# A change to a kernel

A Trainium2 kernel in Tile for eight cores. Each change is traced through the code before it is run; then its result is given, and at the end why.

## The inputs

From the reference program:

~~~python
kernel_name = 'mk_macaron_d2_jaxref_r8_098385'
~~~

The reference program's inputs, by name, type and shape, before any split over the cores:

~~~text
L0_attn_Z_in: bfloat16 [4, 256, 256]
L0_attn_A_l: bfloat16 [32, 32]
L0_attn_r_l: bfloat16 [1]
L0_attn_B_l: bfloat16 [32, 32]
L0_attn_C_l: bfloat16 [32, 32]
L0_ffn_rn_pre1: bfloat16 [256]
L0_ffn_rn_pre2: bfloat16 [256]
L0_ffn_rn_post1: bfloat16 [256]
L0_ffn_rn_post2: bfloat16 [256]
L0_ffn_rn_post: bfloat16 [256]
L0_ffn_w_gate: bfloat16 [256, 1024]
L0_ffn_w_up: bfloat16 [256, 1024]
L0_ffn_w_down: bfloat16 [1024, 256]
L0_ffn_router_w: bfloat16 [256, 8]
L0_ffn_router_scale: bfloat16 [256]
L0_ffn_per_expert_scale: bfloat16 [8]
L0_ffn_we_gate: bfloat16 [8, 256, 128]
L0_ffn_we_up: bfloat16 [8, 256, 128]
L0_ffn_we_down: bfloat16 [8, 128, 256]
L1_attn_w_dkv: bfloat16 [128, 256]
L1_attn_w_q: bfloat16 [256, 256]
L1_attn_w_uk: bfloat16 [256, 128]
L1_attn_w_uv: bfloat16 [256, 128]
L1_attn_w_o: bfloat16 [256, 256]
L1_ffn_wg: bfloat16 [256, 8]
L1_ffn_w1: bfloat16 [8, 128, 256]
L1_ffn_w2: bfloat16 [8, 256, 128]
~~~

## The kernel

This version passes the check below. Lines that stand in the diff are not repeated here, as marked.

~~~python
import numpy as np
from concourse import mybir
import concourse.bass as bass
from concourse.libnrt import (
    PhysicalAddress,
    get_dma_mask_from_physical,
    logical_to_physical_core_id,
)
BF = mybir.dt.bfloat16
FH = mybir.dt.float16
F32 = mybir.dt.float32
ALU = mybir.AluOpType
# ... lines 13 to 19 stand in the diff
    phys = logical_to_physical_core_id(target, arm.node_id_4)
    pa = PhysicalAddress.from_phys(phys, node_id=arm.node_id_4)
    mask = get_dma_mask_from_physical(arm.pa.phys, pa.phys)
    return dict(pid=pa.pnc, routing_id=pa.rid, dma_engine_mask=mask), bin(mask).count("1")
def kernel(tc, ins, outs):
    nc = tc.nc
    V, S, G, PE = nc.vector, nc.scalar, nc.gpsimd, nc.tensor
    out = outs[0]
    groups = [list(range(8))]
    pcol = np.zeros((8, 128, 4), np.float32)
    for k in range(8):
        half = k % 2
        pcol[k, :, 0] = 1.0
        if half == 0:
            pcol[k, :32, 0] = 0.0
        pcol[k, :, 1] = 1.0 - half
        pcol[k, :, 2] = half
    pcol_d = nc.inline_tensor(pcol, name="pcol_d")
    crow = np.zeros((8, 3, 3, 512), np.float16)
    t = np.tile(np.arange(128), 4)
    for k in range(8):
        crow[k, 0, 0] = -t / 16.0
        crow[k, 1, 0] = 1.0
        crow[k, 0, 1] = 1.0
        crow[k, 1, 1] = t / 16.0
        crow[k, 2, 1] = 1.0
        crow[k, 0, 2] = 1.0
        crow[k, 1, 2] = (t - 128) / 16.0 if k % 2 else NEG
        crow[k, 2, 2] = 1.0
    crow_d = nc.inline_tensor(crow, name="crow_d")
    csel = np.zeros((3, 128), np.float16)
    for i in range(4):
        for r in range(3):
            csel[r, 32 * i + 16 + r] = 1.0
    csel_d = nc.inline_tensor(csel, name="csel_d")
    ident_d = nc.inline_tensor(np.eye(128, dtype=np.float16), name="ident_d")
# ... lines 56 to 72 stand in the diff
        eu = W.tile([128, 8, 2, 128], BF, name="eu")
# ... lines 74 to 161 stand in the diff
                PE.transpose(yp[:, j, :], yv[:, j, :], ident[:])
# ... lines 163 to 176 stand in the diff
            V.tensor_scalar(out=hb[:], in0=top[:, 0:1], scalar1=top[:, 1:2], scalar2=-0.5, op0=ALU.add, op1=ALU.mult)
            th = ST.tile([128, 8], F32, name="th")
            S.activation(out=th[:], in_=lg[:], func=ACT.Tanh, bias=hb[:], scale=1.0)
            mk = ST.tile([128, 8], F32, name="mk")
# ... lines 181 to 199 stand in the diff
                    PE.matmul(pa[:, i, :], lhsT=aff[:, 4 * b + i:4 * b + i + 1].to_broadcast([128, 128]), rhs=ident[:],
# ... lines 201 to 225 stand in the diff
            rd = rms(pd[:], "d")
            t1 = A.tile([128, 256], F32, name="t1")
            V.scalar_tensor_tensor(out=t1[:], in0=pd[:], scalar=rd[:], in1=post[:, 0, :], op0=ALU.mult, op1=ALU.mult)
            pm = ps([128, 256])
            for i in range(8):
                PE.matmul(pm[:], lhsT=hm[:, i, :], rhs=ed[:, i, :], start=(i == 0), stop=(i == 7))
# ... lines 232 to 350 stand in the diff
            xt = A.tile([128, 2, 128], FH, name="xt")
            V.tensor_copy(out=xt[:], in_=xp[:])
            lg = ps([128, 8])
            for c in range(2):
                PE.matmul(lg[:], lhsT=xt[:, c, :], rhs=wgr[:, c, :], start=(c == 0), stop=(c == 1))
            top = ST.tile([128, 8], F32, name="top")
# ... lines 357 to 374 stand in the diff
                          start=(e == 0), stop=(e == 7))
            V.scalar_tensor_tensor(out=xo.rearrange("t (p j) -> t j p", j=2), in0=po[:], scalar=rh[:],
# ... lines 377 to 386 stand in the diff
        zt = A.tile([128, 2, 128], FH, name="xt")
        V.tensor_copy(out=zt[:], in_=xp[:])
# ... lines 389 to 470 stand in the diff
        aot = A.tile([128, 2, 128], FH, name="aot")
        V.tensor_copy(out=aot[:], in_=aop[:])
        op_ = ps([128, 256])
        for c in range(2):
# ... lines 475 to 480 stand in the diff
        with tc.collective(replica_groups=groups, shared_outs=[every[:]], sems=1, stream="out") as cc:
            inc = cc.remote_dma_broadcast_einops(every[:], fin[:], remote_sem=cc.sems[0], repeat="R p f -> S p R f")
            cc.wait_inc(cc.sems[0], inc, acquire=[every[:]])
        nc.sync.dma_start(out=out.rearrange("a (h p) d -> p (a h) d", p=128), in_=every[:])
~~~

## The check

Each version is built for the chip and then run in the instruction-level simulator with its race detector on. The run must end, and the outputs must be finite and agree with the reference within bounds. A version can fail by a data race, a semaphore race, a deadlock, NaN or inf, wrong values, a read of memory that it has not written, or a refusal by the build. The simulator fills memory that was never written with NaN and refuses most reads of bytes that still belong to an earlier tile. Tile gives a tile its slot at its first write; tiles of one tag take their slots in the order in which the code first writes them, while other ready work may be reordered; a deadlock over slots is found when the kernel is built. The race detector takes semaphore waits and drains, with what follows from them, as order. Queue order serves between TensorE's matmuls and transposes, except in the row-tile case below; on another engine it does not order a compute instruction's write after an earlier compute instruction's read, whatever the distance. It also counts as data races, when nothing orders them, two engines on one PSUM bank and 32-partition quadrant, reads included; two matmuls from different row tiles of one tiling mode into one bank and quadrant; and two Pool instructions in which different Q7 cores both read or both write the same 16 partitions, the cores being counted from each operand's start partition. A wait on an engine's compute instruction covers its earlier compute instructions. Most reads of SBUF or PSUM bytes last written under another tensor's name are refused, padding included.

## Change 1, to the kernel above

~~~diff
--- before.py
+++ after.py
@@ -13,7 +13,9 @@
 ACT = mybir.ActivationFunctionType
 AX = mybir.AxisListType
 POOL = mybir.EngineType.Pool
+ENG = {mybir.EngineType.PE, mybir.EngineType.Activation, mybir.EngineType.DVE, mybir.EngineType.Pool}
 NEG = -30000.0
+RT = (1.0 + 1e-6) ** -0.5
 def input_shard_spec():
     return {"L0_attn_Z_in": (("core_a", "core_b"), "hbm", None)}
 def _route(arm, target):
@@ -56,17 +58,16 @@
     qi, ki = np.meshgrid(np.arange(128), np.arange(128), indexing="ij")
     mq = np.where(ki <= qi, 0.0, NEG).astype(np.float16)
     mask_d = nc.inline_tensor(np.stack([np.tile(mq, (1, 4)), np.tile(mq.T, (1, 4))], 1), name="mask_d")
-    pid = nc.sync.partition_id()
     with (
         tc.sbuf_pool(name="w", bufs=1) as W,
         tc.sbuf_pool(name="a", bufs=2) as A,
         tc.sbuf_pool(name="st", bufs=2) as ST,
         tc.psum_pool(name="ps", bufs=8) as PS,
+        tc.manual_schedule(engines=ENG),
     ):
         def ps(shape, dtype=F32):
             return PS.tile(shape, dtype, tag="ps", name="ps")
         xb = W.tile([128, 256], BF, name="xb")
-        nc.sync.dma_start(out=xb[:], in_=ins["L0_attn_Z_in"].rearrange("a s d -> (a s) d"))
         wg = W.tile([128, 2, 1024], BF, name="wg")
         wu = W.tile([128, 2, 1024], BF, name="wu")
         eg = W.tile([128, 8, 2, 128], BF, name="eg")
@@ -74,88 +75,98 @@
         wd = W.tile([128, 8, 256], BF, name="wd")
         ed = W.tile([128, 8, 256], BF, name="ed")
         ident = W.tile([128, 128], FH, name="ident")
-        nc.sync.dma_start(out=ident[:], in_=ident_d[:])
         rn = W.tile([128, 3, 2], BF, name="rn")
-        for i, k in enumerate(("rn_pre1", "rn_pre2", "router_scale")):
-            nc.scalar.dma_start(out=rn[:, i, :], in_=ins["L0_ffn_" + k].rearrange("(p j) -> p j", j=2))
         rwb = W.tile([128, 2, 8], BF, name="rwb")
-        nc.scalar.dma_start(out=rwb[:], in_=ins["L0_ffn_router_w"].rearrange("(p j) e -> p j e", j=2))
-        nc.sync.dma_start(out=wg[:], in_=ins["L0_ffn_w_gate"].rearrange("(p j) n -> p j n", j=2))
-        nc.scalar.dma_start(out=wu[:], in_=ins["L0_ffn_w_up"].rearrange("(p j) n -> p j n", j=2))
-        nc.sync.dma_start(out=eg[:], in_=ins["L0_ffn_we_gate"].rearrange("e (p j) m -> p e j m", j=2))
-        nc.scalar.dma_start(out=eu[:], in_=ins["L0_ffn_we_up"].rearrange("e (p j) m -> p e j m", j=2))
-        nc.sync.dma_start(out=wd[:], in_=ins["L0_ffn_w_down"].rearrange("(c p) n -> p c n", p=128))
-        nc.scalar.dma_start(out=ed[:], in_=ins["L0_ffn_we_down"].rearrange("e m h -> m e h"))
         pesb = W.tile([128, 8], BF, name="pesb")
-        G.dma_start(out=pesb[:], in_=ins["L0_ffn_per_expert_scale"][:].partition_broadcast(128))
         post = W.tile([128, 3, 256], BF, name="post")
+        pc = W.tile([128, 4], F32, name="pc")
+        abc = W.tile([32, 3, 32], BF, name="abc")
+        rl = W.tile([128, 1], BF, name="rl")
+        w1n = W.tile([128, 8, 256], BF, name="w1n")
+        w2n = W.tile([128, 8, 2, 128], BF, name="w2n")
+        wgr = W.tile([128, 2, 8], BF, name="wgr")
+        wqn = W.tile([128, 2, 256], BF, name="wqn")
+        won = W.tile([128, 2, 256], BF, name="won")
+        wdkvn = W.tile([128, 256], BF, name="wdkvn")
+        wukn = W.tile([128, 2, 128], BF, name="wukn")
+        wuvn = W.tile([128, 2, 128], BF, name="wuvn")
+        crow_t = W.tile([3, 3, 512], FH, name="crow_t")
+        csel_t = W.tile([3, 128], FH, name="csel_t")
+        maskt = W.tile([128, 2, 512], FH, name="maskt")
+        def vec(k):
+            return ins["L0_ffn_" + k].rearrange("(p j) -> p j", j=2)
+        dma, dma2 = nc.sync.dma_start, nc.scalar.dma_start
+        dma(out=xb[:], in_=ins["L0_attn_Z_in"].rearrange("a s d -> (a s) d"))
+        dma2(out=ident[:], in_=ident_d[:])
+        dma2(out=rn[:, 0, :], in_=vec("rn_pre1"))
+        dma(out=wg[:], in_=ins["L0_ffn_w_gate"].rearrange("(p j) n -> p j n", j=2))
+        dma2(out=rn[:, 1, :], in_=vec("rn_pre2"))
+        dma2(out=rn[:, 2, :], in_=vec("router_scale"))
+        dma2(out=rwb[:], in_=ins["L0_ffn_router_w"].rearrange("(p j) e -> p j e", j=2))
+        dma(out=wu[:], in_=ins["L0_ffn_w_up"].rearrange("(p j) n -> p j n", j=2))
+        dma(out=pesb[:], in_=ins["L0_ffn_per_expert_scale"][:].partition_broadcast(128))
+        dma(out=eg[:], in_=ins["L0_ffn_we_gate"].rearrange("e (p j) m -> p e j m", j=2))
+        dma(out=eu[:], in_=ins["L0_ffn_we_up"].rearrange("e (p j) m -> p e j m", j=2))
+        dma(out=wd[:], in_=ins["L0_ffn_w_down"].rearrange("(c p) n -> p c n", p=128))
+        dma(out=ed[:], in_=ins["L0_ffn_we_down"].rearrange("e m h -> m e h"))
         for i, k in enumerate(("rn_post1", "rn_post2", "rn_post")):
-            G.dma_start(out=post[:, i, :], in_=ins["L0_ffn_" + k][:].partition_broadcast(128))
-        pc = W.tile([128, 4], F32, name="pc")
-        nc.sync.dma_start(out=pc[:], in_=pcol_d[bass.ds(pid, 1), :, :].rearrange("o p c -> (o p) c"))
-        abc = W.tile([32, 3, 32], BF, name="abc")
+            dma(out=post[:, i, :], in_=ins["L0_ffn_" + k][:].partition_broadcast(128))
         for i, k in enumerate(("A_l", "B_l", "C_l")):
-            G.dma_start(out=abc[:, i, :], in_=ins["L0_attn_" + k][:, :])
-        rl = W.tile([128, 1], BF, name="rl")
-        G.dma_start(out=rl[:], in_=ins["L0_attn_r_l"][:].partition_broadcast(128))
-        w1n = W.tile([128, 8, 256], BF, name="w1n")
-        nc.sync.dma_start(out=w1n[:], in_=ins["L1_ffn_w1"].rearrange("e h d -> h e d"))
-        w2n = W.tile([128, 8, 2, 128], BF, name="w2n")
-        nc.scalar.dma_start(out=w2n[:], in_=ins["L1_ffn_w2"].rearrange("e (p j) h -> p e j h", j=2))
-        wgr = W.tile([128, 2, 8], BF, name="wgr")
-        nc.sync.dma_start(out=wgr[:], in_=ins["L1_ffn_wg"].rearrange("(c p) e -> p c e", p=128))
-        wqn = W.tile([128, 2, 256], BF, name="wqn")
-        nc.sync.dma_start(out=wqn[:], in_=ins["L1_attn_w_q"].rearrange("(c p) d -> p c d", p=128))
-        won = W.tile([128, 2, 256], BF, name="won")
-        nc.scalar.dma_start(out=won[:], in_=ins["L1_attn_w_o"].rearrange("(c p) d -> p c d", p=128))
-        wdkvn = W.tile([128, 256], BF, name="wdkvn")
-        nc.sync.dma_start(out=wdkvn[:], in_=ins["L1_attn_w_dkv"][:, :])
-        wukn = W.tile([128, 2, 128], BF, name="wukn")
-        nc.scalar.dma_start(out=wukn[:], in_=ins["L1_attn_w_uk"].rearrange("(c p) k -> p c k", p=128))
-        wuvn = W.tile([128, 2, 128], BF, name="wuvn")
-        nc.sync.dma_start(out=wuvn[:], in_=ins["L1_attn_w_uv"].rearrange("(c p) k -> p c k", p=128))
-        crow_t = W.tile([3, 3, 512], FH, name="crow_t")
-        nc.sync.dma_start(out=crow_t[:], in_=crow_d[bass.ds(pid, 1), :, :, :].rearrange("o r s t -> (o r) s t"))
-        csel_t = W.tile([3, 128], FH, name="csel_t")
-        nc.scalar.dma_start(out=csel_t[:], in_=csel_d[:])
-        maskt = W.tile([128, 2, 512], FH, name="maskt")
-        nc.scalar.dma_start(out=maskt[:], in_=mask_d[:])
+            dma(out=abc[:, i, :], in_=ins["L0_attn_" + k][:, :])
+        dma(out=rl[:], in_=ins["L0_attn_r_l"][:].partition_broadcast(128))
+        pid = nc.sync.partition_id()
+        dma(out=pc[:], in_=pcol_d[bass.ds(pid, 1), :, :].rearrange("o p c -> (o p) c"))
+        dma(out=w1n[:], in_=ins["L1_ffn_w1"].rearrange("e h d -> h e d"))
+        dma(out=w2n[:], in_=ins["L1_ffn_w2"].rearrange("e (p j) h -> p e j h", j=2))
+        dma(out=wqn[:], in_=ins["L1_attn_w_q"].rearrange("(c p) d -> p c d", p=128))
+        dma(out=won[:], in_=ins["L1_attn_w_o"].rearrange("(c p) d -> p c d", p=128))
+        dma(out=wdkvn[:], in_=ins["L1_attn_w_dkv"][:, :])
+        dma(out=wukn[:], in_=ins["L1_attn_w_uk"].rearrange("(c p) k -> p c k", p=128))
+        dma(out=wuvn[:], in_=ins["L1_attn_w_uv"].rearrange("(c p) k -> p c k", p=128))
+        dma(out=wgr[:], in_=ins["L1_ffn_wg"].rearrange("(c p) e -> p c e", p=128))
+        dma(out=crow_t[:], in_=crow_d[bass.ds(pid, 1), :, :, :].rearrange("o r s t -> (o r) s t"))
+        dma(out=csel_t[:], in_=csel_d[:])
+        dma(out=maskt[:], in_=mask_d[:])
+        fz = W.tile([128, 512], BF, name="fz")
+        V.memset(fz[:], 0.0)
         cpow = W.tile([128, 2], F32, name="cpow")
         G.memset(cpow[:], -0.5)
-        identb = W.tile([128, 128], BF, name="identb")
-        V.tensor_copy(out=identb[:], in_=ident[:])
+        dummy = W.tile([128, 2], F32, name="dummy")
+        S.activation(out=dummy[:, 0:1], in_=fz[:, 0:1], func=ACT.Gelu_apprx_tanh)
+        def fill(n, cols=512):
+            if n:
+                p = ps([128, 512])
+                for _ in range(n):
+                    PE.matmul(p[:, 0:cols], lhsT=fz[:, 0:128], rhs=fz[:, 0:cols], start=True, stop=True)
+        fill(9)
         rnf = W.tile([128, 3, 2], F32, name="rnf")
-        V.tensor_copy(out=rnf[:], in_=rn[:])
         rwf = W.tile([128, 2, 8], F32, name="rwf")
         rwh = W.tile([128, 2, 2, 8], FH, name="rwh")
-        for j in range(2):
-            V.tensor_scalar(out=rwf[:, j, :], in0=rwb[:, j, :], scalar1=rnf[:, 2, j:j + 1], scalar2=0.0625,
-                            op0=ALU.mult, op1=ALU.mult)
-        V.tensor_copy(out=rwh[:, 0], in_=rwf[:])
-        V.tensor_tensor(out=rwh[:, 1], in0=rwf[:], in1=rwh[:, 0], op=ALU.subtract)
         pesh = W.tile([128, 8], F32, name="pesh")
-        V.tensor_scalar(out=pesh[:], in0=pesb[:], scalar1=0.5, scalar2=None, op0=ALU.mult)
         posth = W.tile([128, 256], F32, name="posth")
-        G.tensor_scalar(out=posth[:], in0=post[:, 2, :], scalar1=0.5, scalar2=None, op0=ALU.mult)
-        def rsq(o, i, n=1):
-            G.tensor_tensor(out=o, in0=i, in1=cpow[:, 0:n], op=ALU.pow)
+        def rsq(i, eps, name):
+            o = ST.tile([128, 1], F32, name=name)
+            G.tensor_scalar(out=o[:], in0=i, scalar1=eps, scalar2=-0.5, op0=ALU.add, op1=ALU.pow)
+            return o
         def stats(x):
             s6 = ST.tile([128, 6], F32, name="s6")
             V.bn_stats(out=s6[:], in_=x)
             mv = ST.tile([128, 2], F32, name="mv")
             V.bn_aggr(out=mv[:], in_=s6[:])
             return mv
-        def layernorm_scale(mv, scale, bias):
-            u = ST.tile([128, 1], F32, name="u")
-            V.tensor_scalar(out=u[:], in0=mv[:, 1:2], scalar1=scale, scalar2=bias, op0=ALU.mult, op1=ALU.add)
-            rs = ST.tile([128, 1], F32, name="rs")
-            rsq(rs[:], u[:])
-            return rs
-        def ffn0(x):
+        def normed(x, eps):
             mv = stats(x)
-            rs = layernorm_scale(mv, 1.0 + 1e-6, 1e-11)
+            rs = rsq(mv[:, 1:2], eps, "rs")
+            z = A.tile([128, 256], FH, name="z")
+            V.tensor_scalar(out=z[:], in0=x, scalar1=mv[:, 0:1], scalar2=rs[:], op0=ALU.subtract, op1=ALU.mult)
+            return z
+        def ffn0(x, first):
+            mv = stats(x)
+            rs = rsq(mv[:, 1:2], 1e-11 / (1.0 + 1e-6), "rs")
             y = A.tile([128, 256], FH, name="y")
             V.tensor_scalar(out=y[:], in0=x, scalar1=mv[:, 0:1], scalar2=rs[:], op0=ALU.subtract, op1=ALU.mult)
+            if first:
+                V.tensor_scalar(out=rnf[:, 0], in0=rn[:, 0], scalar1=RT, scalar2=None, op0=ALU.mult)
             yp = ps([128, 2, 128], FH)
             yv = y[:].rearrange("t (p j) -> t j p", j=2)
             for j in range(2):
@@ -163,14 +174,43 @@
             y1 = A.tile([128, 2, 128], FH, name="y1")
             y2 = A.tile([128, 2, 128], FH, name="y2")
             yr = A.tile([128, 2, 128], FH, name="yr")
+            V.tensor_scalar(out=y1[:, 0, :], in0=yp[:, 0, :], scalar1=rnf[:, 0, 0:1], scalar2=None, op0=ALU.mult)
+            S.mul(out=y1[:, 1, :], in_=yp[:, 1, :], mul=rnf[:, 0, 1:2])
+            S.copy(out=yr[:], in_=yp[:])
+            if first:
+                V.tensor_scalar(out=rnf[:, 1:3], in0=rn[:, 1:3], scalar1=RT, scalar2=None, op0=ALU.mult)
             for j in range(2):
-                V.tensor_scalar(out=y1[:, j, :], in0=yp[:, j, :], scalar1=rnf[:, 0, j:j + 1], scalar2=None, op0=ALU.mult)
-            S.copy(out=yr[:], in_=yp[:])
-            for j in range(2):
-                S.mul(out=y2[:, j, :], in_=yp[:, j, :], mul=rnf[:, 1, j:j + 1])
+                V.tensor_scalar(out=y2[:, j, :], in0=yp[:, j, :], scalar1=rnf[:, 1, j:j + 1], scalar2=None, op0=ALU.mult)
+            if first:
+                for j in range(2):
+                    V.tensor_scalar(out=rwf[:, j, :], in0=rwb[:, j, :], scalar1=rnf[:, 2, j:j + 1], scalar2=0.0625,
+                                    op0=ALU.mult, op1=ALU.mult)
+                V.tensor_copy(out=rwh[:, 0], in_=rwf[:])
+                V.tensor_tensor(out=rwh[:, 1], in0=rwf[:], in1=rwh[:, 0], op=ALU.subtract)
+                V.tensor_scalar(out=pesh[:], in0=pesb[:], scalar1=0.5, scalar2=None, op0=ALU.mult)
+            def pair(b, wa, wb, y):
+                pg, pu = ps([128, 4, 128]), ps([128, 4, 128])
+                for p, w in ((pg, wa), (pu, wb)):
+                    for i in range(4):
+                        for j in range(2):
+                            PE.matmul(p[:, i, :], lhsT=w(4 * b + i, j), rhs=y[:, j, :], start=(j == 0), stop=(j == 1))
+                return pg, pu
+            def gelu(p):
+                g = A.tile([128, 4, 128], FH, name="g")
+                S.activation(out=g[:], in_=p[:], func=ACT.Gelu_apprx_tanh)
+                return g
+            h = A.tile([128, 8, 128], FH, name="h")
+            hm = A.tile([128, 8, 128], FH, name="hm")
+            affb = A.tile([128, 8, 128], FH, name="affb")
+            dg, du = (lambda n, j: wg[:, j, n * 128:(n + 1) * 128]), (lambda n, j: wu[:, j, n * 128:(n + 1) * 128])
+            mg, mu = (lambda n, j: eg[:, n, j, :]), (lambda n, j: eu[:, n, j, :])
+            pg, pu = pair(0, dg, du, y1)
             lg = ps([128, 8])
             for i, (j, hl) in enumerate(((0, 0), (0, 1), (1, 0), (1, 1))):
                 PE.matmul(lg[:], lhsT=yr[:, j, :], rhs=rwh[:, hl, j, :], start=(i == 0), stop=(i == 3))
+            g = gelu(pg)
+            V.tensor_tensor(out=h[:, 0:4, :], in0=pu[:], in1=g[:], op=ALU.mult)
+            pg, pu = pair(1, dg, du, y1)
             top = ST.tile([128, 8], F32, name="top")
             V.max(out=top[:], in_=lg[:])
             hb = ST.tile([128, 1], F32, name="hb")
@@ -181,19 +221,8 @@
             V.scalar_tensor_tensor(out=mk[:], in0=lg[:], scalar=top[:, 1:2], in1=pesh[:], op0=ALU.is_ge, op1=ALU.mult)
             aff = ST.tile([128, 8], FH, name="aff")
             V.scalar_tensor_tensor(out=aff[:], in0=th[:], scalar=1.0, in1=mk[:], op0=ALU.add, op1=ALU.mult)
-            h = A.tile([128, 8, 128], FH, name="h")
-            hm = A.tile([128, 8, 128], FH, name="hm")
-            affb = A.tile([128, 8, 128], FH, name="affb")
-            for b in range(2):
-                pg, pu = ps([128, 4, 128]), ps([128, 4, 128])
-                for p, w in ((pg, wg), (pu, wu)):
-                    for i in range(4):
-                        for j in range(2):
-                            PE.matmul(p[:, i, :], lhsT=w[:, j, (4 * b + i) * 128:(4 * b + i + 1) * 128], rhs=y1[:, j, :],
-                                      start=(j == 0), stop=(j == 1))
-                g = A.tile([128, 4, 128], FH, name="g")
-                S.activation(out=g[:], in_=pg[:], func=ACT.Gelu_apprx_tanh)
-                V.tensor_tensor(out=h[:, 4 * b:4 * b + 4, :], in0=pu[:], in1=g[:], op=ALU.mult)
+            g = gelu(pg)
+            V.tensor_tensor(out=h[:, 4:8, :], in0=pu[:], in1=g[:], op=ALU.mult)
             for b in range(2):
                 pa = ps([128, 4, 128])
                 for i in range(4):
@@ -201,25 +230,16 @@
                               start=True, stop=True)
                 S.copy(out=affb[:, 4 * b:4 * b + 4, :], in_=pa[:])
             for b in range(2):
-                pg, pu = ps([128, 4, 128]), ps([128, 4, 128])
-                for p, w in ((pg, eg), (pu, eu)):
-                    for i in range(4):
-                        for j in range(2):
-                            PE.matmul(p[:, i, :], lhsT=w[:, 4 * b + i, j, :], rhs=y2[:, j, :], start=(j == 0), stop=(j == 1))
-                g = A.tile([128, 4, 128], FH, name="g")
-                S.activation(out=g[:], in_=pg[:], func=ACT.Gelu_apprx_tanh)
-                gu = A.tile([128, 4, 128], FH, name="gu")
-                V.tensor_tensor(out=gu[:], in0=pu[:], in1=g[:], op=ALU.mult)
-                V.tensor_tensor(out=hm[:, 4 * b:4 * b + 4, :], in0=gu[:], in1=affb[:, 4 * b:4 * b + 4, :], op=ALU.mult)
+                pg, pu = pair(b, mg, mu, y2)
+                g = gelu(pg)
+                ga = A.tile([128, 4, 128], FH, name="ga")
+                V.tensor_tensor(out=ga[:], in0=g[:], in1=affb[:, 4 * b:4 * b + 4, :], op=ALU.mult)
+                V.tensor_tensor(out=hm[:, 4 * b:4 * b + 4, :], in0=pu[:], in1=ga[:], op=ALU.mult)
             junk = A.tile([128, 256], F32, name="junk")
             def rms(p, n):
                 s = ST.tile([128, 1], F32, name="ss" + n)
-                S.activation(out=junk[:], in_=p, func=ACT.Square, accum_out=s[:])
-                u = ST.tile([128, 1], F32, name="us" + n)
-                V.tensor_scalar(out=u[:], in0=s[:], scalar1=1.0 / 256, scalar2=1e-6, op0=ALU.mult, op1=ALU.add)
-                r = ST.tile([128, 1], F32, name="rr" + n)
-                rsq(r[:], u[:])
-                return r
+                S.activation(out=junk[:], in_=p, func=ACT.Square, scale=0.0625, accum_out=s[:])
+                return rsq(s[:], 1e-6, "rr" + n)
             pd = ps([128, 256])
             for i in range(8):
                 PE.matmul(pd[:], lhsT=h[:, i, :], rhs=wd[:, i, :], start=(i == 0), stop=(i == 7))
@@ -232,119 +252,156 @@
             rm = rms(pm[:], "m")
             t2 = A.tile([128, 256], F32, name="t2")
             V.tensor_tensor(out=t2[:], in0=pm[:], in1=post[:, 1, :], op=ALU.mult)
+            if first:
+                V.tensor_scalar(out=posth[:], in0=post[:, 2, :], scalar1=0.5, scalar2=None, op0=ALU.mult)
             o = A.tile([128, 256], F32, name="o")
             V.scalar_tensor_tensor(out=o[:], in0=t2[:], scalar=rm[:], in1=t1[:], op0=ALU.mult, op1=ALU.add)
             ro = rms(o[:], "o")
             op = A.tile([128, 256], F32, name="op")
-            G.tensor_tensor(out=op[:], in0=o[:], in1=posth[:], op=ALU.mult)
+            V.tensor_tensor(out=op[:], in0=o[:], in1=posth[:], op=ALU.mult)
             xo = A.tile([128, 256], F32, name="xo")
             V.scalar_tensor_tensor(out=xo[:], in0=op[:], scalar=ro[:], in1=x, op0=ALU.mult, op1=ALU.add)
             return xo
-        x1 = ffn0(xb[:])
-        gtp = ps([32, 32])
-        PE.matmul(gtp[:], lhsT=abc[:, 2, :], rhs=abc[:, 1, :], start=True, stop=True)
-        gt = W.tile([32, 32], FH, name="gt")
-        V.tensor_copy(out=gt[:], in_=gtp[:])
+        identb = W.tile([128, 128], BF, name="identb")
+        w1t = W.tile([128, 2, 8, 128], BF, name="w1t")
+        w2t = W.tile([128, 8, 2, 128], BF, name="w2t")
+        wqt = W.tile([128, 2, 4, 128], BF, name="wqt")
+        wot = W.tile([128, 2, 256], BF, name="wot")
+        wdkvt = W.tile([128, 2, 128], BF, name="wdkvt")
+        wukt = W.tile([128, 4, 128], BF, name="wukt")
+        wuvt = W.tile([128, 256], BF, name="wuvt")
+        negm = W.tile([128, 4, 128], FH, name="negm")
+        vas = [W.tile([128, 16, 17], FH, name=f"va{s}") for s in range(2)]
+        er = W.tile([1, 2, 256], BF, name="er")
+        gt = W.tile([64, 64], FH, name="gt")
+        G.memset(wqt[:], 0.0)
+        G.memset(wukt[:], 0.0)
+        def copy(e, out, in_):
+            if e is S:
+                S.copy(out=out, in_=in_)
+            else:
+                V.tensor_copy(out=out, in_=in_)
+        def tw1(c):
+            p = ps([128, 8, 128], BF)
+            for e in range(8):
+                PE.transpose(p[:, e, :], w1n[:, e, c * 128:(c + 1) * 128], identb[:])
+            return lambda e: copy(e, w1t[:, c], p[:])
+        def tw2(b):
+            p = ps([128, 4, 2, 128], BF)
+            for e in range(4):
+                for j in range(2):
+                    PE.transpose(p[:, e, j, :], w2n[:, 4 * b + e, j, :], identb[:])
+            return lambda e: copy(e, w2t[:, 4 * b:4 * b + 4], p[:])
+        def twq():
+            p = ps([128, 2, 2, 128], BF)
+            for c in range(2):
+                for oc in range(2):
+                    PE.transpose(p[:, c, oc, :], wqn[:, oc, c * 128:(c + 1) * 128], identb[:])
+            def evac():
+                for c in range(2):
+                    S.activation(out=wqt[:, c].rearrange("d g (i r) -> d (g i) r", r=32)[:, :, 0:16],
+                                 in_=p[:, c].rearrange("d o (h r) -> d (o h) r", r=16), func=ACT.Copy, scale=0.25)
+            return evac
+        def two():
+            p = ps([128, 2, 2, 128], BF)
+            for c in range(2):
+                for oc in range(2):
+                    PE.transpose(p[:, c, oc, :], won[:, oc, c * 128:(c + 1) * 128], identb[:])
+            return lambda e: copy(e, wot[:], p[:].rearrange("d c o q -> d c (o q)"))
+        def tkv():
+            p = ps([128, 6, 128], BF)
+            for c in range(2):
+                PE.transpose(p[:, c, :], wdkvn[:, c * 128:(c + 1) * 128], identb[:])
+                PE.transpose(p[:, 2 + c, :], wukn[:, c, :], identb[:])
+                PE.transpose(p[:, 4 + c, :], wuvn[:, c, :], identb[:])
+            def evac(e):
+                copy(e, wdkvt[:], p[:, 0:2, :])
+                copy(e, wukt[:].rearrange("d g (i r) -> d (g i) r", r=32)[:, :, 0:16],
+                     p[:, 2:4, :].rearrange("d o (h r) -> d (o h) r", r=16))
+                copy(e, wuvt[:], p[:, 4:6, :].rearrange("d o q -> d (o q)"))
+            return evac
+        x1 = ffn0(xb[:], True)
+        mv = stats(x1[:])
+        rs = rsq(mv[:, 1:2], 1e-5, "rs")
+        G.memset(er[:], 0.0)
+        G.memset(er[:, 0, 127:128], 1.0)
+        G.memset(er[:, 1, 255:256], -1e30)
+        G.memset(gt[:], 0.0)
+        V.tensor_copy(out=identb[:], in_=ident[:])
+        c2 = W.tile([32, 2, 32], BF, name="c2")
+        for i in range(2):
+            V.tensor_copy(out=c2[:, i, :], in_=abc[:, 2, :])
+        ec = tw1(0)
+        ec(S)
+        z = A.tile([128, 256], FH, name="z")
+        V.tensor_scalar(out=z[:], in0=x1[:], scalar1=mv[:, 0:1], scalar2=rs[:], op0=ALU.subtract, op1=ALU.mult)
+        zs = A.tile([64, 256], FH, name="zs")
+        V.tensor_copy(out=zs[0:32, :], in_=z[0:32, :])
+        gtp = ps([64, 32])
+        PE.matmul(gtp[:], lhsT=c2[:].rearrange("k a b -> k (a b)"), rhs=abc[:, 1, :], start=True, stop=True)
         atp = ps([32, 32], BF)
         PE.transpose(atp[:], abc[:, 0, :], identb[0:32, 0:32])
+        ec = tw1(1)
+        ec(S)
+        xz = A.tile([128, 256], F32, name="xz")
+        with tc.collective(replica_groups=groups, shared_outs=[zs[32:64, :]], sems=1, stream="x") as cc:
+            n = 0
+            for arm in tc.SwitchCoreId([POOL], n=128):
+                to, n = _route(arm, arm.logical ^ 1)
+                cc.remote_dma(zs[32:64, :], z[0:32, :], remote_sem=cc.sems[0], **to)
+            G.tensor_tensor(out=xz[:], in0=x1[:], in1=z[:], op=ALU.add)
+            cc.wait_inc(cc.sems[0], n, acquire=[zs[32:64, :]])
+        for s in range(2):
+            G.memset(vas[s][:, :, 16:17], 1.0)
+        G.memset(negm[:], 0.0)
         mt = W.tile([128, 128], FH, name="mt")
         rd_ = W.tile([128, 1], F32, name="rdm")
         V.tensor_tensor(out=rd_[:], in0=rl[:], in1=pc[:, 0:1], op=ALU.mult)
+        V.tensor_scalar(out=gt[0:32, 0:32], in0=gtp[0:32, :], scalar1=pc[0:32, 1:2], scalar2=None, op0=ALU.mult)
+        V.tensor_scalar(out=gt[32:64, 32:64], in0=gtp[32:64, :], scalar1=pc[32:64, 2:3], scalar2=None, op0=ALU.mult)
         V.tensor_scalar(out=mt[:], in0=ident[:], scalar1=rd_[:], scalar2=None, op0=ALU.mult)
         V.scalar_tensor_tensor(out=mt[0:32, 0:32], in0=atp[:], scalar=pc[0:32, 1:2], in1=mt[0:32, 0:32],
                                op0=ALU.mult, op1=ALU.add)
-        er = W.tile([1, 2, 256], BF, name="er")
-        G.memset(er[:], 0.0)
-        G.memset(er[:, 0, 127:128], 1.0)
-        G.memset(er[:, 1, 255:256], -1e30)
-        mv = stats(x1[:])
-        rs = layernorm_scale(mv, 1.0, 1e-5)
-        z = A.tile([128, 256], FH, name="z")
-        V.tensor_scalar(out=z[:], in0=x1[:], scalar1=mv[:, 0:1], scalar2=rs[:], op0=ALU.subtract, op1=ALU.mult)
-        zr = W.tile([32, 256], FH, name="zr")
-        with tc.collective(replica_groups=groups, shared_outs=[zr[:]], sems=1, stream="x") as cc:
-            n = 0
-            for arm in tc.SwitchCoreId([POOL], n=128):
-                to, n = _route(arm, arm.logical ^ 1)
-                cc.remote_dma(zr[:], z[0:32, :], remote_sem=cc.sems[0], **to)
-            cc.wait_inc(cc.sems[0], n, acquire=[zr[:]])
-        xz = A.tile([128, 256], F32, name="xz")
-        G.tensor_tensor(out=xz[:], in0=x1[:], in1=z[:], op=ALU.add)
-        X0 = A.tile([32, 256], FH, name="X0")
-        V.tensor_scalar(out=X0[:], in0=z[0:32, :], scalar1=pc[0:32, 1:2], scalar2=None, op0=ALU.mult)
-        X = A.tile([32, 256], FH, name="X")
-        V.scalar_tensor_tensor(out=X[:], in0=zr[:], scalar=pc[0:32, 2:3], in1=X0[:], op0=ALU.mult, op1=ALU.add)
-        gxp = ps([32, 256])
-        PE.matmul(gxp[:], lhsT=gt[:], rhs=X[:], start=True, stop=True)
-        gx = A.tile([32, 256], FH, name="gx")
-        V.tensor_copy(out=gx[:], in_=gxp[:])
-        sp = ps([128, 2, 256])
-        PE.matmul(sp[:, 0, :], lhsT=X[:, 0:128], rhs=gx[:], start=True, stop=True)
-        PE.matmul(sp[:, 1, :], lhsT=er[:, 0, 0:128], rhs=er[:, 1, :], start=True, stop=False)
-        PE.matmul(sp[:, 1, :], lhsT=X[:, 128:256], rhs=gx[:], start=False, stop=True)
-        att = A.tile([128, 2, 256], FH, name="att")
-        S.activation(out=att[:, 0, :], in_=sp[:, 0, :], func=ACT.Relu)
-        V.tensor_scalar(out=att[:, 1, :], in0=sp[:, 1, :], scalar1=0.0, scalar2=None, op0=ALU.max)
+        e20 = tw2(0)
+        e20(V)
         zmp = ps([128, 2, 128])
         for c in range(2):
             PE.matmul(zmp[:, c, :], lhsT=z[:, c * 128:(c + 1) * 128], rhs=mt[:], start=True, stop=True)
         zm = A.tile([128, 2, 128], FH, name="zm")
         S.copy(out=zm[:], in_=zmp[:])
+        e21 = tw2(1)
+        sp = ps([128, 2, 256])
+        PE.matmul(sp[:, 1, :], lhsT=er[:, 0, 0:128], rhs=er[:, 1, :], start=True, stop=False)
+        gxp = ps([64, 256])
+        PE.matmul(gxp[:], lhsT=gt[:], rhs=zs[:], start=True, stop=True)
+        gx = A.tile([64, 256], FH, name="gx")
+        V.tensor_copy(out=gx[:], in_=gxp[:])
+        PE.matmul(sp[:, 0, :], lhsT=zs[:, 0:128], rhs=gx[:], start=False, stop=True)
+        PE.matmul(sp[:, 1, :], lhsT=zs[:, 128:256], rhs=gx[:], start=False, stop=True)
+        att = A.tile([128, 2, 256], FH, name="att")
+        S.activation(out=att[:, 0, :], in_=sp[:, 0, :], func=ACT.Relu)
+        V.tensor_scalar(out=att[:, 1, :], in0=sp[:, 1, :], scalar1=0.0, scalar2=None, op0=ALU.max)
+        e21(S)
         yp = ps([128, 256])
         for c in range(2):
             PE.matmul(yp[:], lhsT=zm[:, c, :], rhs=att[:, c, :], start=(c == 0), stop=(c == 1))
         x2 = A.tile([128, 256], F32, name="x2")
         V.tensor_tensor(out=x2[:], in0=yp[:], in1=xz[:], op=ALU.add)
-        x3 = ffn0(x2[:])
-        w1t = W.tile([128, 2, 8, 128], BF, name="w1t")
-        w2t = W.tile([128, 8, 2, 128], BF, name="w2t")
-        for c in range(2):
-            p = ps([128, 8, 128], BF)
-            for e in range(8):
-                PE.transpose(p[:, e, :], w1n[:, e, c * 128:(c + 1) * 128], identb[:])
-            V.tensor_copy(out=w1t[:, c], in_=p[:])
-        for b in range(2):
-            p = ps([128, 4, 2, 128], BF)
-            for e in range(4):
-                for j in range(2):
-                    PE.transpose(p[:, e, j, :], w2n[:, 4 * b + e, j, :], identb[:])
-            S.copy(out=w2t[:, 4 * b:4 * b + 4], in_=p[:])
-        wqt = W.tile([128, 2, 4, 128], BF, name="wqt")
-        wot = W.tile([128, 2, 256], BF, name="wot")
-        wdkvt = W.tile([128, 2, 128], BF, name="wdkvt")
-        wukt = W.tile([128, 4, 128], BF, name="wukt")
-        wuvt = W.tile([128, 256], BF, name="wuvt")
-        G.memset(wqt[:], 0.0)
-        G.memset(wukt[:], 0.0)
-        p = ps([128, 2, 2, 128], BF)
-        for c in range(2):
-            for oc in range(2):
-                PE.transpose(p[:, c, oc, :], wqn[:, oc, c * 128:(c + 1) * 128], identb[:])
-        for c in range(2):
-            V.tensor_scalar(out=wqt[:, c].rearrange("d g (i r) -> d (g i) r", r=32)[:, :, 0:16],
-                            in0=p[:, c].rearrange("d o (h r) -> d (o h) r", r=16),
-                            scalar1=0.25, scalar2=None, op0=ALU.mult)
-        p = ps([128, 2, 2, 128], BF)
-        for c in range(2):
-            for oc in range(2):
-                PE.transpose(p[:, c, oc, :], won[:, oc, c * 128:(c + 1) * 128], identb[:])
-        S.copy(out=wot[:], in_=p[:].rearrange("d c o q -> d c (o q)"))
-        p = ps([128, 6, 128], BF)
-        for c in range(2):
-            PE.transpose(p[:, c, :], wdkvn[:, c * 128:(c + 1) * 128], identb[:])
-            PE.transpose(p[:, 2 + c, :], wukn[:, c, :], identb[:])
-            PE.transpose(p[:, 4 + c, :], wuvn[:, c, :], identb[:])
-        S.copy(out=wdkvt[:], in_=p[:, 0:2, :])
-        V.tensor_copy(out=wukt[:].rearrange("d g (i r) -> d (g i) r", r=32)[:, :, 0:16],
-                      in_=p[:, 2:4, :].rearrange("d o (h r) -> d (o h) r", r=16))
-        S.copy(out=wuvt[:], in_=p[:, 4:6, :].rearrange("d o q -> d (o q)"))
+        eq = twq()
+        eq()
+        eo = two()
+        ek = tkv()
+        fill(2)
+        x3 = ffn0(x2[:], False)
+        S.activation(out=dummy[:, 1:2], in_=fz[:, 0:1], func=ACT.Exp)
+        eo(S)
+        ek(S)
+        fill(12)
         def ffn1(x, xo):
             mv = stats(x)
+            rs = rsq(mv[:, 1:2], 1e-5, "rs")
             xc = A.tile([128, 256], FH, name="xc")
             V.tensor_scalar(out=xc[:], in0=x, scalar1=mv[:, 0:1], scalar2=None, op0=ALU.subtract)
-            rs = layernorm_scale(mv, 1.0, 1e-5)
-            rh = ST.tile([128, 1], F32, name="rh")
-            G.tensor_scalar(out=rh[:], in0=rs[:], scalar1=0.5, scalar2=None, op0=ALU.mult)
             xp = ps([128, 2, 128], FH)
             for c in range(2):
                 PE.transpose(xp[:, c, :], xc[:, c * 128:(c + 1) * 128], ident[:])
@@ -357,18 +414,23 @@
             V.max(out=top[:], in_=lg[:])
             mb = ST.tile([128, 8], BF, name="mb")
             V.tensor_scalar(out=mb[:], in0=lg[:], scalar1=top[:, 3:4], scalar2=-1e30, op0=ALU.is_lt, op1=ALU.mult)
+            rh = ST.tile([128, 1], F32, name="rh")
+            V.tensor_scalar(out=rh[:], in0=rs[:], scalar1=0.5, scalar2=None, op0=ALU.mult)
             h = A.tile([128, 8, 128], FH, name="h")
+            pp = [ps([128, 4, 128]) for _ in range(2)]
             for b in range(2):
-                p = ps([128, 4, 128])
                 for i in range(4):
                     for c in range(2):
-                        PE.matmul(p[:, i, :], lhsT=w1t[:, c, 4 * b + i, :], rhs=xt[:, c, :], start=(c == 0), stop=False)
-                    PE.matmul(p[:, i, :], lhsT=mb[:, 4 * b + i:4 * b + i + 1].to_broadcast([128, 128]), rhs=identb[:],
-                              start=False, stop=True)
-                if b == 0:
-                    S.activation(out=h[:, 0:4, :], in_=p[:], func=ACT.Relu)
-                else:
-                    V.tensor_scalar(out=h[:, 4:8, :], in0=p[:], scalar1=0.0, scalar2=None, op0=ALU.max)
+                        PE.matmul(pp[b][:, i, :], lhsT=w1t[:, c, 4 * b + i, :], rhs=xt[:, c, :],
+                                  start=(i == 0 and c == 0), stop=False)
+            for b in range(2):
+                for i in range(4):
+                    PE.matmul(pp[b][:, i, :], lhsT=mb[:, 4 * b + i:4 * b + i + 1].to_broadcast([128, 128]), rhs=identb[:],
+                              start=False, stop=(i == 3))
+            for k in range(2):
+                S.activation(out=h[:, 2 * k:2 * k + 2, :], in_=pp[0][:, 2 * k:2 * k + 2, :], func=ACT.Relu)
+                V.tensor_scalar(out=h[:, 4 + 2 * k:6 + 2 * k, :], in0=pp[1][:, 2 * k:2 * k + 2, :], scalar1=0.0, scalar2=None,
+                                op0=ALU.max)
             po = ps([128, 2, 128])
             for e in range(8):
                 PE.matmul(po[:].rearrange("t j p -> t (j p)"), lhsT=h[:, e, :], rhs=w2t[:, e].rearrange("h j p -> h (j p)"),
@@ -377,10 +439,14 @@
                                    in1=x.rearrange("t (p j) -> t j p", j=2), op0=ALU.mult, op1=ALU.add)
         x4 = A.tile([128, 256], F32, name="x4")
         ffn1(x3[:], x4[:])
-        mv = stats(x4[:])
-        rs = layernorm_scale(mv, 1.0, 1e-5)
-        z = A.tile([128, 256], FH, name="z")
-        V.tensor_scalar(out=z[:], in0=x4[:], scalar1=mv[:, 0:1], scalar2=rs[:], op0=ALU.subtract, op1=ALU.mult)
+        qp, kp0 = ps([128, 4, 128]), ps([128, 4, 128])
+        PE.matmul(qp[:].rearrange("r g t -> r (g t)"), lhsT=csel_t[:], rhs=crow_t[:, 0, :], start=True, stop=False)
+        PE.matmul(kp0[:].rearrange("r g t -> r (g t)"), lhsT=csel_t[:], rhs=crow_t[:, 1, :], start=True, stop=False)
+        p0 = [ps([128, 4, 128]) for _ in range(4)]
+        for i in range(4):
+            PE.matmul(p0[i][:].rearrange("q h k -> q (h k)"), lhsT=ident[:], rhs=maskt[:, 0, :], start=True, stop=False)
+        fill(4)
+        z = normed(x4[:], 1e-5)
         xp = ps([128, 2, 128], FH)
         for c in range(2):
             PE.transpose(xp[:, c, :], z[:, c * 128:(c + 1) * 128], ident[:])
@@ -389,82 +455,87 @@
         ckp = ps([128, 128])
         for c in range(2):
             PE.matmul(ckp[:], lhsT=wdkvt[:, c, :], rhs=zt[:, c, :], start=(c == 0), stop=(c == 1))
+        for g in range(4):
+            for c in range(2):
+                PE.matmul(qp[:, g, :], lhsT=wqt[:, c, g, :], rhs=zt[:, c, :], start=False, stop=(g == 3 and c == 1))
         ck = W.tile([128, 128], FH, name="ck")
         V.tensor_copy(out=ck[:], in_=ckp[:])
         ckr = W.tile([128, 128], FH, name="ckr")
+        qt = W.tile([128, 4, 128], FH, name="qt")
+        kts = [W.tile([128, 4, 128], FH, name=f"kt{s}") for s in range(2)]
+        def evac2(dst, src):
+            S.copy(out=dst[:, 0:2, :], in_=src[:, 0:2, :])
+            V.tensor_copy(out=dst[:, 2:4, :], in_=src[:, 2:4, :])
+        for g in range(4):
+            PE.matmul(kp0[:, g, :], lhsT=wukt[:, g, :], rhs=ck[:], start=False, stop=(g == 3))
+        evac2(qt, qp)
+        evac2(kts[0], kp0)
         with tc.collective(replica_groups=groups, shared_outs=[ckr[:]], sems=1, stream="kv") as cc:
             for arm in tc.SwitchCoreId([POOL], n=128):
                 to, n = _route(arm, arm.logical ^ 1)
                 cc.remote_dma(ckr[:], ck[:], remote_sem=cc.sems[0], **to)
             cc.wait_inc(cc.sems[0], n, acquire=[ckr[:]])
-        qp = ps([128, 4, 128])
-        PE.matmul(qp[:].rearrange("r g t -> r (g t)"), lhsT=csel_t[:], rhs=crow_t[:, 0, :], start=True, stop=False)
+        vp = ps([128, 16, 16])
+        PE.matmul(vp[:].rearrange("t h r -> t (h r)"), lhsT=ck[:], rhs=wuvt[:], start=True, stop=True)
+        S.copy(out=vas[0][:, :, 0:16], in_=vp[:])
+        mx = [W.tile([128, 16], F32, name=f"mx{s}") for s in range(2)]
+        def scores(p, s, tiles, start, kq):
+            for g in range(4):
+                for i in tiles:
+                    r = slice(32 * i, 32 * i + 32)
+                    a, b = (kts[s], kq) if kq is not qt else (kq, kts[s])
+                    PE.matmul(p[i][:, g, :], lhsT=a[r, g, :], rhs=b[r, g, :], start=(start and g == 0), stop=(g == 3))
+        def rowmax(p, s, i):
+            V.tensor_reduce(out=mx[s][:, 4 * i:4 * i + 4], in_=p[i][:], axis=AX.X, op=ALU.max)
+        scores(p0, 0, range(4), False, qt)
+        for i in range(4):
+            rowmax(p0, 0, i)
+        nm0 = ST.tile([128, 16], F32, name="nm0")
+        V.tensor_scalar(out=nm0[:], in0=mx[0][:], scalar1=-1.0, scalar2=None, op0=ALU.mult)
+        kp1 = ps([128, 4, 128])
+        PE.matmul(kp1[:].rearrange("r g t -> r (g t)"), lhsT=csel_t[:], rhs=crow_t[:, 2, :], start=True, stop=False)
+        fill(3)
         for g in range(4):
-            for c in range(2):
-                PE.matmul(qp[:, g, :], lhsT=wqt[:, c, g, :], rhs=zt[:, c, :], start=False, stop=(g == 3 and c == 1))
-        qt = W.tile([128, 4, 128], FH, name="qt")
-        S.copy(out=qt[:], in_=qp[:])
-        kts, vas = [], []
-        negm = W.tile([128, 4, 128], FH, name="negm")
-        G.memset(negm[:], 0.0)
-        mx = [W.tile([128, 16], F32, name=f"mx{s}") for s in range(2)]
-        for s, src in enumerate((ck, ckr)):
-            kp = ps([128, 4, 128])
-            PE.matmul(kp[:].rearrange("r g t -> r (g t)"), lhsT=csel_t[:], rhs=crow_t[:, 1 + s, :], start=True, stop=False)
+            PE.matmul(kp1[:, g, :], lhsT=wukt[:, g, :], rhs=ckr[:], start=False, stop=(g == 3))
+        S.copy(out=kts[1][:], in_=kp1[:])
+        vp = ps([128, 16, 16])
+        PE.matmul(vp[:].rearrange("t h r -> t (h r)"), lhsT=ckr[:], rhs=wuvt[:], start=True, stop=True)
+        S.copy(out=vas[1][:, :, 0:16], in_=vp[:])
+        p1 = [ps([128, 4, 128]) for _ in range(4)]
+        scores(p1, 1, (0, 1), True, qt)
+        scores(p1, 1, (2, 3), True, qt)
+        for i in range(4):
+            rowmax(p1, 1, i)
+        p0 = [ps([128, 4, 128]) for _ in range(4)]
+        for i in range(4):
+            PE.matmul(p0[i][:].rearrange("k h q -> k (h q)"), lhsT=ident[:], rhs=maskt[:, 1, :], start=True, stop=False)
+        V.scalar_tensor_tensor(out=negm[:].rearrange("q g (i r) -> q i g r", r=32)[:, :, :, 18],
+                               in0=mx[1][:].rearrange("q (i g) -> q i g", i=4), scalar=-1.0,
+                               in1=nm0[:].rearrange("q (i g) -> q i g", i=4), op0=ALU.mult, op1=ALU.min)
+        for g in range(4):
+            PE.matmul(qp[:, g, :], lhsT=negm[:, g, :], rhs=ident[:], start=False, stop=(g == 3))
+        qt2 = W.tile([128, 4, 128], FH, name="qt2")
+        evac2(qt2, qp)
+        p1 = [ps([128, 4, 128]) for _ in range(4)]
+        scores(p0, 0, range(4), False, qt2)
+        scores(p1, 1, range(4), True, qt2)
+        pts = [W.tile([128, 16, 128], FH, name=f"pt{s}") for s in range(2)]
+        for i in range(4):
+            for s in range(2):
+                S.activation(out=pts[s][:, 4 * i:4 * i + 4, :], in_=(p0, p1)[s][i][:], func=ACT.Exp)
+        ov = ps([128, 4, 4, 17])
+        rc = ST.tile([128, 4, 4], F32, name="rc")
+        ao = A.tile([128, 256], FH, name="ao")
+        aov = ao[:].rearrange("q (g i r) -> q g i r", i=4, r=16)
+        for i in range(4):
             for g in range(4):
-                PE.matmul(kp[:, g, :], lhsT=wukt[:, g, :], rhs=src[:], start=False, stop=(g == 3))
-            kt = W.tile([128, 4, 128], FH, name=f"kt{s}")
-            S.copy(out=kt[:], in_=kp[:])
-            vp = ps([128, 16, 16])
-            PE.matmul(vp[:].rearrange("t h r -> t (h r)"), lhsT=src[:], rhs=wuvt[:], start=True, stop=True)
-            va = W.tile([128, 16, 17], FH, name=f"va{s}")
-            G.memset(va[:, :, 16:17], 1.0)
-            V.tensor_copy(out=va[:, :, 0:16], in_=vp[:])
-            kts.append(kt)
-            vas.append(va)
-            pp = [ps([128, 4, 128]) for _ in range(4)]
-            if s == 0:
-                for i in range(4):
-                    PE.matmul(pp[i][:].rearrange("q h k -> q (h k)"), lhsT=ident[:], rhs=maskt[:, 0, :], start=True, stop=False)
-            for g in range(4):
-                for i in range(4):
-                    r = slice(32 * i, 32 * i + 32)
-                    PE.matmul(pp[i][:, g, :], lhsT=qt[r, g, :], rhs=kt[r, g, :], start=(s == 1), stop=(s == 1 or g == 3))
-            for i in range(4):
-                V.tensor_reduce(out=mx[s][:, 4 * i:4 * i + 4], in_=pp[i][:], axis=AX.X, op=ALU.max)
-        m = ST.tile([128, 16], F32, name="m")
-        V.tensor_tensor(out=m[:], in0=mx[0][:], in1=mx[1][:], op=ALU.max)
-        V.tensor_scalar(out=negm[:].rearrange("q g (i r) -> q i g r", r=32)[:, :, :, 18],
-                        in0=m[:].rearrange("q (i g) -> q i g", i=4), scalar1=-1.0,
-                        scalar2=None, op0=ALU.mult)
-        np_ = ps([128, 4, 128])
-        for g in range(4):
-            PE.matmul(np_[:, g, :], lhsT=negm[:, g, :], rhs=ident[:], start=True, stop=True)
-        qt2 = W.tile([128, 4, 128], FH, name="qt2")
-        V.tensor_tensor(out=qt2[:], in0=np_[:], in1=qt[:], op=ALU.add)
-        ov = ps([128, 16, 17])
-        pts = []
-        for s in range(2):
-            pt = W.tile([128, 16, 128], FH, name=f"pt{s}")
-            pts.append(pt)
-            pp = [ps([128, 4, 128]) for _ in range(4)]
-            if s == 0:
-                for i in range(4):
-                    PE.matmul(pp[i][:].rearrange("k h q -> k (h q)"), lhsT=ident[:], rhs=maskt[:, 1, :], start=True, stop=False)
-            for g in range(4):
-                for i in range(4):
-                    r = slice(32 * i, 32 * i + 32)
-                    PE.matmul(pp[i][:, g, :], lhsT=kts[s][r, g, :], rhs=qt2[r, g, :], start=(s == 1), stop=(s == 1 or g == 3))
-            for i in range(4):
-                S.activation(out=pt[:, 4 * i:4 * i + 4, :], in_=pp[i][:], func=ACT.Exp)
-        for h in range(16):
-            for s in range(2):
-                PE.matmul(ov[:, h, :], lhsT=pts[s][:, 4 * (h % 4) + h // 4, :], rhs=vas[s][:, h, :], start=(s == 0), stop=(s == 1))
-        rc = ST.tile([128, 16], F32, name="rc")
-        V.reciprocal(out=rc[:], in_=ov[:, :, 16])
-        ao = A.tile([128, 256], FH, name="ao")
-        V.tensor_tensor(out=ao[:].rearrange("q (h r) -> q h r", r=16), in0=ov[:, :, 0:16],
-                        in1=rc[:].unsqueeze(2).to_broadcast([128, 16, 16]), op=ALU.mult)
+                for s in range(2):
+                    PE.matmul(ov[:, g, i, :], lhsT=pts[s][:, 4 * i + g, :], rhs=vas[s][:, 4 * g + i, :],
+                              start=(s == 0), stop=(s == 1))
+            V.reciprocal(out=rc[:, :, i], in_=ov[:, :, i, 16])
+            V.tensor_tensor(out=aov[:, :, i, :], in0=ov[:, :, i, 0:16],
+                            in1=rc[:, :, i].unsqueeze(2).to_broadcast([128, 4, 16]), op=ALU.mult)
+            fill((3, 3, 3, 2)[i])
         aop = ps([128, 2, 128], FH)
         for c in range(2):
             PE.transpose(aop[:, c, :], ao[:, c * 128:(c + 1) * 128], ident[:])
@@ -475,6 +546,7 @@
             PE.matmul(op_[:], lhsT=aot[:, c, :], rhs=wot[:, c, :], start=(c == 0), stop=(c == 1))
         x5 = A.tile([128, 256], F32, name="x5")
         V.tensor_tensor(out=x5[:], in0=op_[:], in1=x4[:], op=ALU.add)
+        fill(4)
         fin = W.tile([128, 256], BF, name="fin")
         ffn1(x5[:], fin[:])
         every = W.tile([128, 8, 256], BF, name="every")
~~~

### Trace

**Step 1, the hunks in order.**
- Constants: `ENG` and `RT` are new. `manual_schedule(engines=ENG)` fixes issue order on PE, ACT, DVE and Pool.
- Loads move to `dma`/`dma2`; `pid` is read later. `fz`, `dummy` and `fill` are new, the last using tag "ps".
- `rsq` becomes one Pool `tensor_scalar` (add, pow); `normed` is new.
- `ffn0`: RT folded into `rnf`, a new order, `pair`, `gelu`, `ga`, `rms` with scale 0.0625.
- Weight transposes move between stages as closures. Block attention uses `zs`, a 64x64 `gt` and `c2`; `er` goes first into `sp`.
- `ffn1`: two banks `pp`, one start per bank, evacuation in halves.
- Attention: early `qp`, `kp0`, `p0`; `evac2`; `scores`; `negm` accumulated into `qp`; `ov` as [128,4,4,17], read once per i.

**Step 2, loads and first reads.** `fz` is written by `V.memset(fz[:], 0.0)` before the dummy activation and `fill(9)`. `ident`, `rn`, `rwb`, `pesb`, `post`, `pc` and `abc` each keep one load covering the tile: `rn` indices 0, 1, 2 and `post` and `abc` by loop. `pid` precedes both of its uses. `cpow` and `dummy` are written and never read, so no NaN comes from them.

**Step 3, the RT algebra.** The old scale was (v(1+1e-6)+1e-11)^-0.5. That equals RT times (v + 1e-11/(1+1e-6))^-0.5, and `rsq` gets exactly that eps. Does every use of `y` pick up RT? `y1` takes `rnf[:, 0]`, `y2` takes `rnf[:, 1]`, and the router takes `rnf[:, 2]` through `rwf`. `rnf[:, 0]` is written before `y1`, and `rnf[:, 1:3]` before `y2` and `rwf`. Call two reuses them. For `rms`, (x/16)^2 summed is the sum over 256, plus 1e-6: equal. The Pool operands are SBUF tiles (`mv`, `s`), so no PSUM rule is touched.

**Step 4, order inside `ffn0`.** PE: pair 0, `lg`, pair 1, `pa`, then experts. ACT: gelu 0, tanh, gelu 1, `affb`. DVE: h[0:4], top, hb, mk, aff, h[4:8]. Tanh waits for `hb`, which waits for `lg` and h[0:4], which waits for gelu 0, earlier on ACT. `pa` waits for `aff`, which waits for tanh. No cycle. In `pair`, each i closes (j=0 start, j=1 add) before the next start clears the bank's bits, and the data stay.

**Step 5, shared-bank reads.** `y1[:, 0]` is read by V and `y1[:, 1]` by S from one `yp` bank; `evac2` has S and V on one bank. Is that a collision? The dependency tracker serialises two engines in one bank of one tensor, whatever the columns; manual order does not remove those waits. Closed. The same holds for `ov`: PE for i=1 writes the bank that V reads for i=0, and the tracker places a wait.

**Step 6, `zs`.** The old X is the even core's z. Now `zs[0:32]` holds own z and `zs[32:64]` the partner's. `c2` holds C twice, so `gtp[0:32]` and `gtp[32:64]` are the same 32x32 product. `gt` is blockdiag(G·pc1, G·pc2) over a zero memset. An even core (1,0) keeps own, an odd core (0,1) keeps the partner's. `gx` is 64 rows, and zs^T gx gives the one needed term. All 64 partitions are written: V copies 0-31, the remote DMA lands 32-63 behind `acquire=[zs[32:64, :]]`. The V write and the remote write share no bytes. The Pool add into `xz` between send and wait reads only `x1` and `z`. Each partner sends before it waits, so there is no cross-core cycle.

**Step 7, `sp` bits.** `er` into `sp[:, 1]` with start=True clears the whole 2 KiB bank and sets columns 256-511. On the chip, `sp[:, 0]` with start=False then finds clear bits and overwrites; `sp[:, 1]` adds. The Trainium skill's PSUM page allows exactly this, one first_mm per bank with disjoint columns. Row tiles: K=1, then K=64, both start at row 0. Moreover the second waits for `gx`, read from `gxp`, a PE product issued after `er`; that wait covers `er`.

**Step 8, `ffn1` banks.** `pp[b]`: start at i=0, c=0; i=0, c=1 adds; i=1, c=0 overwrites clear bits; i=3 likewise. Then `mb` adds to each. The halves read by S cover h 0-1 and 2-3, and V covers 4-5 and 6-7. All eight are written before `po`.

**Step 9, `qp` and `negm`.** The csel product writes all of `qp` with start, `wqt` adds, and `evac2(qt, qp)` reads. On the chip, `negm` then adds with start=False onto set bits; last_mm changes nothing there. Row 18 of each block gets min(-mx1, -mx0) = -max; index 4i+g agrees on both sides. Q row 18 was 0 and K row 18 is 1. `qt2` has the same values as before.

**Step 10, `scores`.** With `qt`: lhsT is q, rhs is k, output [q,k]. With `qt2`: lhsT is k, output [k,q], with mask 1 the transpose. For start=True only g=0 starts; g=1..3 overwrite clear bits. Tile i writes only bank `p[i]`, so row tiles 0, 32, 64 and 96 never share a bank. Could a reused bank meet another row tile? Earlier score tiles are released only after `rowmax`, which waited for PE. `fill` tiles have no reader, but they are full-array matmuls, another tiling mode, as is the mask product.

**Step 11, PSUM slots, 8.** Early attention: `qp`, `kp0`, four `p0` = 6, then fill, `xp` or `ckp` = 7. After `kp0` is evacuated: 5 plus `vp`. First `p1`: `qp` + 4, old `p0` released by `rowmax`. Second `p0`: `qp` + 4 once `p1` is reduced. Second `p1` is first written after `evac2(qt2, qp)`: 4 + 4 = 8, exactly full. `ov` then needs one, freed by the Exp of `p0[0]`, which no later PE tile blocks. The loop's fills take more freed slots. In the second `ffn0`, `eo` and `ek` stay live: 2 + pg, pu, lg, pg, pu = 7. No slot cycle.

**Step 12, `ov` and the tail.** The last element ends at 272*4 = 1088 bytes, one bank. Each (g,i) has s=0 start, s=1 add, adjacent. `pts[:, 4i+g]` pairs with `vas[:, 4g+i]`, head h=4g+i, and `aov` places it at g, i. `rc[:, :, i]` is written just before it is read. Column 16 of `vas` is memset to 1.

**Step 13, moved transposes.** `wqt` and `wukt` are zeroed by Pool before the strided copies; `eq()` takes no argument, and its definition takes none. `identb` is written before `tw1(0)`. Every consumer of `w1t`, `w2t` and `wot` comes later.

**Step 14, weighing.** No fault was found. The riskiest new access is the partner's write into half of `zs`, closed by `acquire=[zs[32:64, :]]`; next is the exactly full slot count, closed by the release of `qp` in `evac2(qt2, qp)`. Doubt remains over builder behaviour under manual order. The forecast is a pass.

Verdict before the run: it passes the check (chance of passing: 77 in 100).

### Result

The version was refused by the build.

~~~text
AssertionError: tensor_scalar on nc.gpsimd: op0=add and op1=pow must each be one of bypass, add, subtract, mult, max, min, is_equal, is_gt, is_ge, is_le, is_lt, the Pool engine's TENSOR_SCALAR op set (neuron-cc: NCC_IXCG966 "Instruction engine check failed (Pool)"; a bit-vector op pair is a Vector-engine-only form there, NCC_IBIR766). not_equal and the bit-vector ops run on nc.vector.tensor_scalar; divide, pow, mod and abs_max on neither engine's tensor_scalar
~~~

## Why change 1 failed

Another version passed the same check. Against the failing version (the hunks that bear on the fault; 6 others are left out):

~~~diff
--- before.py
+++ after.py
@@ -146,7 +146,9 @@
         posth = W.tile([128, 256], F32, name="posth")
         def rsq(i, eps, name):
             o = ST.tile([128, 1], F32, name=name)
-            G.tensor_scalar(out=o[:], in0=i, scalar1=eps, scalar2=-0.5, op0=ALU.add, op1=ALU.pow)
+            u = ST.tile([128, 1], F32, name="u")
+            G.tensor_scalar(out=u[:], in0=i, scalar1=eps, scalar2=None, op0=ALU.add)
+            G.tensor_tensor(out=o[:], in0=u[:], in1=cpow[:, 0:1], op=ALU.pow)
             return o
         def stats(x):
             s6 = ST.tile([128, 6], F32, name="s6")
~~~

The new `rsq` fuses two steps into one Pool instruction: `G.tensor_scalar(out=o[:], in0=i, scalar1=eps, scalar2=-0.5, op0=ALU.add, op1=ALU.pow)`. The message states the rule: on `nc.gpsimd`, both ops of a `tensor_scalar` must come from a fixed list (bypass, add, subtract, mult, max, min and five comparisons). `add` is on it and `pow` is not, so the builder's assertion fires while the instruction is being created. The first such call is in `ffn0(xb[:], True)`, on `mv[:, 1:2]`, and every later `rsq` call would meet the same assertion. The rule comes from the message.

The version before the change kept the two apart. A Vector `tensor_scalar` did mult and add into `u`, and Pool did only `G.tensor_tensor(out=o, in0=i, in1=cpow[:, 0:n], op=ALU.pow)`. The power was a `tensor_tensor` there, a different instruction that passed.

The repair, hunk 1, adds `eps` into a new tile `u` with an `add`-only Pool `tensor_scalar`, then raises it with `tensor_tensor` against `cpow[:, 0:1]`. That cures the fault: the illegal form is gone and the value is the same.

On a chip. The build refuses this version, so no program exists and nothing reaches a chip.

The trace in hindsight. Step 3 checked the algebra and then closed the operands with "The Pool operands are SBUF tiles (`mv`, `s`), so no PSUM rule is touched." It tested the memory and never the op pair, assuming that an op accepted in Pool's `tensor_tensor` is accepted in its `tensor_scalar`. The printed diff held a sign: it kept `cpow` and `G.memset(cpow[:], -0.5)` but removed the only reader. Step 2 noted "`cpow` and `dummy` are written and never read" and used this only to rule out NaN. A tensor of exponents where an immediate would have been simpler suggested that the immediate form was unavailable, though only the message settles that.

Step 9 says of `qp` that `negm` adds after `evac2(qt, qp)` has read it. The build stopped before that was tested, and Step 11's slot count was likewise not tested by this run.

To carry over. When a change fuses two engine instructions into one or moves an ALU op to another instruction form, check each op against what that engine accepts in that form; `pow` in Pool's `tensor_tensor` does not license `pow` in its `tensor_scalar`.
